# A change to a kernel

A Trainium2 kernel in raw Bass. Each change is traced through the code before it is run; then its result is given, and at the end why.

## The inputs

The reference program's inputs, by name, type and shape:

~~~text
x: float32 [6250, 256]
src: int32 [100000]
dst: int32 [100000]
edge_attr_256: float32 [100000, 256]
edge_attr_64: float32 [100000, 64]
edge_weight: float32 [100000]
L0_gnn_W: float32 [256, 256]
L0_gnn_att_src: float32 [4, 64]
L0_gnn_att_dst: float32 [4, 64]
L0_gnn_bias: float32 [256]
L0_gnn_prelu_a: float32 [1]
L1_gnn_W1: float32 [256, 256]
L1_gnn_b1: float32 [256]
L1_gnn_W2: float32 [256, 256]
L1_gnn_b2: float32 [256]
L1_gnn_gamma: float32 [256]
L1_gnn_beta: float32 [256]
L2_gnn_W: float32 [256, 256]
L2_gnn_b: float32 [256]
L3_gnn_Wq: float32 [256, 256]
L3_gnn_bq: float32 [256]
L3_gnn_Wk: float32 [256, 256]
L3_gnn_bk: float32 [256]
L3_gnn_Wv: float32 [256, 256]
L3_gnn_bv: float32 [256]
L3_gnn_We: float32 [64, 32]
L3_gnn_be: float32 [32]
L3_gnn_Wo: float32 [256, 256]
L3_gnn_bo: float32 [256]
L3_gnn_ln1_g: float32 [256]
L3_gnn_ln1_b: float32 [256]
L3_gnn_ln2_g: float32 [256]
L3_gnn_ln2_b: float32 [256]
L3_gnn_W1: float32 [256, 1024]
L3_gnn_b1: float32 [1024]
L3_gnn_W2: float32 [1024, 256]
L3_gnn_b2: float32 [256]
L3_gnn_alpha: float32 [1]
L3_gnn_beta: float32 [1]
~~~

## The kernel

This version passes the check below. Parts that the changes do not touch are left out, as marked.

~~~python
import numpy as np
from contextlib import ExitStack, contextmanager
import concourse.bass as bass
from concourse import mybir
F32 = mybir.dt.float32
I32 = mybir.dt.int32
BF16 = mybir.dt.bfloat16
ALU = mybir.AluOpType
ACT = mybir.ActivationFunctionType
AX = mybir.AxisListType
P = 128
N = 6250
E = 100000
D = 256
# ... lines 15 to 19 left out
GROUP = 4
RING = 4
STEPS = -(-(EDGE_TILES + NODE_TILES - 1) // (GROUP * RING)) * GROUP * RING
# ... lines 23 to 31 left out
BIG = 1.0e30
# ... lines 33 to 36 left out
    def sem(name):
        held.append(nc.alloc_semaphore(name=name))
        return held[-1]
# ... lines 40 to 44 left out
    def __init__(self, eng, sem, base=0):
        self.eng, self.sem, self.base, self.n = eng, sem, base, 0
    def tick(self, ins):
        ins.then_inc(self.sem, 1)
        self.n += 1
        return ins
# ... lines 51 to 69 left out
def one_ahead(eng, nc, table, top, ahead, now, depth=1):
    def one_pass(it, last):
        steps = None
        if table is not None:
            steps = load_indices(nc, eng, table, it * (RING * GROUP), RING * GROUP, top)
# ... lines 75 to 95 left out
    def sb(name, shape, dt=F32):
        return ctx.enter_context(nc.sbuf_tensor(name, shape, dt))
    def dram(name, shape, dt=F32):
        return nc.dram_tensor(name, shape, dt, kind="Internal").ap()
    k.lane = sb("lane", [P, 1])
    k.iota = sb("iota", [P, P])
    k.ident = sb("ident", [P, P])
# ... lines 103 to 112 left out
    k.psum = ctx.enter_context(nc.psum_tensor("psum", [P, 8, 512], F32))
# ... lines 114 to 152 left out
def transpose_pair(pe, psum_bank, rows, ident, halves=2):
# ... lines 154 to 158 left out
def prepare(nc, k, src, dst, weight, gcn_bias, x, w, att_src, att_dst, bias):
    with ExitStack() as ctx:
        def sb(name, shape, dt=F32):
            return ctx.enter_context(nc.sbuf_tensor(name, shape, dt))
        sem = ctx.enter_context(semaphores(nc))
# ... lines 164 to 195 left out
        link = sb("p_link", [1, 4, STEPS])
# ... lines 197 to 251 left out
        def _(pool):
# ... lines 253 to 265 left out
            pool.dma_start(k.rows_link.rearrange("(o a) s -> o a s", o=1), link[:]).then_inc(tables_stored, 16)
# ... lines 267 to 275 left out
        def _(act):
            act.dma_start(bias_row[:], gcn_bias.partition_broadcast(P)).then_inc(bias_landed, 16)
            act.wait_ge(bias_landed, 16)
            for half in k.gcn[1].rearrange("(h t p) d -> h p t d", h=2, p=P):
                act.dma_start(half, bias_row[:].unsqueeze(1).to_broadcast([P, NT // 2, D])).then_inc(table_out, 16)
            act.wait_ge(zeroed, 1)
            for table in k.gcn[2:]:
                for half in table.rearrange("(h t p) d -> h p t d", h=2, p=P):
                    act.dma_start(half, zero[:].unsqueeze(1).to_broadcast([P, NT // 2, D])).then_inc(table_out, 16)
# ... lines 285 to 424 left out
        def _(pe):
# ... lines 426 to 469 left out
            for it in passes(pe, NODE_PASSES):
                for b in range(PAIRS):
# ... lines 472 to 474 left out
                    transpose_pair(pe, k.psum[:, TURN_BANK + b % BANKS], xin[b], k.ident[:]).then_inc(turned, 1)
# ... lines 476 to 484 left out
def gat_edges(nc, k):
    H = 4
    SB = P // H
# ... lines 488 to 490 left out
    W = D + 2 * H + 1
    T = SB + 1
    NADD = SB + 2
    SETUP = 5
    with ExitStack() as ctx:
        def sb(name, shape, dt=F32):
            return ctx.enter_context(nc.sbuf_tensor(name, shape, dt))
        sem = ctx.enter_context(semaphores(nc))
        idx = [sb(f"e0_idx{u}", [P, SB], I32) for u in range(2)]
        rows = [sb(f"e0_rows{u}", [P, SB, W]) for u in range(2)]
# ... lines 501 to 506 left out
        far = [sb(f"e0_far{u}", [1, 2, H, T]) for u in range(2)]
        logit = sb("e0_logit", [P, H, SB])
        local = sb("e0_local", [P, P])
        links = sb("e0_links", [1, 2, H, SB])
        step_down = sb("e0_step_down", [1, H])
# ... lines 512 to 515 left out
        scale = sb("e0_scale", [P, H])
# ... lines 517 to 531 left out
        def _(sp):
            sp.wait_ge(cleared, SETUP)
            for it in ends_apart(sp, ROUNDS):
                for u in range(2):
# ... lines 536 to 540 left out
                    for a in range(2):
                        at = n * SB if a == 0 else (STEPS - SB) - n * SB
                        for to, row, lo in ((join, a, 1), (gap, 2 + a, 0)):
                            sp.dma_start(to[u][0:1, a, :, lo:lo + SB],
                                         k.rows_link[row:row + 1, bass.ds(at, SB)].unsqueeze(1)
                                         .to_broadcast([1, H, SB])).then_inc(tables_landed[u], 16)
# ... lines 547 to 566 left out
        def _(act):
            for u in range(2):
                act.copy(idx[u][:], k.src_idx[:, u * SB:(u + 1) * SB]).then_inc(idx_ready, 1)
            def weigh(n, u, q):
                for s in range(q * GROUP, (q + 1) * GROUP):
                    for h in range(H // 2, H):
                        at = slice(h * (D // H), (h + 1) * (D // H))
                        ins = act.activation(rows[u][:, s, at], rows[u][:, s, at], ACT.Copy,
                                             scale=rows[u][:, s, D + h:D + h + 1])
                ins.then_inc(half_weighed, 1)
            for it in ends_apart(act, ROUNDS):
                for u in range(2):
                    n = it * 2 + u
                    start = isinstance(it, int) and it == 0 and u == 0
                    for q in range(GB):
                        if not start:
                            if q == 0:
                                act.wait_ge(weight_ready, 2 * n)
# ... lines 585 to 588 left out
                        if q == 5:
                            act.wait_ge(step_ready, n + 1)
                            act.activation(shrink[:], step_down[:], ACT.Exp).then_inc(shrink_ready, 1)
                    act.wait_ge(arg_ready, n + 1)
                    act.activation(k.psum[:, WEIGHT, 0:P], logit[:].rearrange("p h s -> p (h s)"), ACT.Exp
                                   ).then_inc(weight_ready, 1)
                    act.activation(by_step(rows[u][:, :, D:D + H]), logit[:], ACT.Exp).then_inc(weight_ready, 1)
            act.wait_ge(weight_ready, 2 * BLOCKS)
# ... lines 597 to 599 left out
        def _(pe):
# ... lines 601 to 613 left out
            def add_up(n, u, q):
# ... lines 615 to 617 left out
                for s in range(GROUP):
                    pe.wait_ge(added, n * NADD + q * GROUP + s + (3 if q else 1))
# ... lines 620 to 625 left out
            for it in ends_apart(pe, ROUNDS):
                for u in range(2):
# ... lines 628 to 630 left out
                    for q in range(GB):
# ... lines 632 to 637 left out
                        if q == 4:
                            pe.wait_ge(local_ready, n + 1)
                            pe.matmul(k.psum[0:1, TURN, P:2 * P], local[:, P - 1:P], k.ident[:], start=True, stop=True)
                            pe.matmul(k.psum[0:1, TURN, 2 * P:3 * P], local[:, 0:1], k.anti[:], start=True, stop=True
                                      ).then_inc(ends_ready, 1)
                            pe.transpose(k.psum[:, BACK, 0:P], local[:], k.ident[:])
# ... lines 644 to 658 left out
        def _(dve):
            OPS = 13
            dve.sem_inc(spread_ready, RING)
            dve.sem_inc(added, GROUP)
# ... lines 663 to 665 left out
            for u in range(2):
                setup.tick(dve.memset(join[u][:], -BIG))
                setup.tick(dve.memset(far[u][:], -BIG))
            setup.wait()
            assert setup.n == SETUP
            dve.wait_ge(half_cleared, 1)
            def spread_group(n, u, q):
# ... lines 673 to 675 left out
                if q == 0:
                    dve.tensor_scalar(first[u][:], drow[0][:, 0:1], k.lane[:, 0:1], None, ALU.is_equal)
                dve.tensor_scalar(spread[q % 2][:], drow[q % RING][:], k.lane[:, 0:1], None, ALU.is_equal
# ... lines 679 to 684 left out
            def weigh(n, u, q):
                if q == 0:
                    dve.wait_ge(weight_ready, 2 * n + 2)
                at = slice(q * GROUP, (q + 1) * GROUP)
                w = k.psum[:, WEIGHT, 0:P].rearrange("p (h s) -> p s h", h=H)[:, at, 0:H // 2]
                half = rows[u][:, at, 0:D // 2].rearrange("p s (h c) -> p s h c", h=H // 2)
                dve.tensor_tensor(half, half, w.unsqueeze(3).to_broadcast([P, GROUP, H // 2, D // H]), ALU.mult
                                  ).then_inc(weighed, 1)
            def rescale(n, j):
                at = k.acc[:, bass.ds(j, 1), :].rearrange("p o w -> p (o w)")
                dve.wait_ge(added, n * NADD + GROUP)
                dve.tensor_tensor(at[:, 0:D].rearrange("p (h c) -> p h c", h=H),
                                  at[:, 0:D].rearrange("p (h c) -> p h c", h=H),
                                  scale[:].unsqueeze(2).to_broadcast([P, H, D // H]), ALU.mult).then_inc(added, 1)
                dve.tensor_tensor(at[:, D:D + H], at[:, D:D + H], scale[:], ALU.mult).then_inc(added, 1)
            def add_group(n, q, js):
                for s in range(GROUP):
                    st = q * GROUP + s
                    dve.wait_ge(summed, n * SB + st + 1 + 2 * SB)
                    dve.wait_ge(added, n * NADD + 2 + st + GROUP)
                    at = k.acc[:, bass.ds(js[st % 16], 1), :].rearrange("p o w -> p (o w)")
                    dve.tensor_tensor(at, at, k.psum[:, s, 0:W], ALU.add).then_inc(added, 1)
# ... lines 707 to 716 left out
            def local_max(n, it, u, ch):
                dve.wait_ge(turned, n + 1)
                dve.wait_ge(tables_landed[u], (it + 1) * (16 * (H + 4)))
                ch.then(dve.tensor_tensor_scan(local[:], stop[u][:, 0:P], k.psum[:, TURN, 0:P], -BIG,
                                               ALU.add, ALU.max))
                dve.tensor_tensor_scan(local[:, ::-1], stop[u][:, P:0:-1], local[:, ::-1], -BIG, ALU.add, ALU.max
                                       ).then_inc(local_ready, 1)
            def link_steps(n, u, ch):
                dve.wait_ge(ends_ready, n + 1)
                ends = k.psum[0:1, TURN, P:3 * P].rearrange("o (a h s) -> o a h s", a=2, h=H)
                ch.tick(dve.tensor_copy(far[u][:, 0, :, 0], far[1 - u][:, 0, :, SB]))
                ch.then(dve.tensor_copy(far[u][:, :, :, 1:T], ends))
                ch.then(dve.tensor_tensor_scan(far[u][:].rearrange("o a h s -> o (a h s)"),
                                               join[u][:].rearrange("o a h s -> o (a h s)"),
                                               far[u][:].rearrange("o a h s -> o (a h s)"), -BIG, ALU.add, ALU.max))
                dve.tensor_tensor(links[:], far[u][:, :, :, 0:SB], gap[u][:], ALU.add).then_inc(links_ready, 1)
                ch.then(dve.tensor_tensor(step_down[:], far[u][:, 0, :, 0], far[u][:, 1, ::-1, SB], ALU.subtract))
                dve.tensor_scalar(step_down[:], step_down[:], 0.0, None, ALU.min).then_inc(step_ready, 1)
            def find_top(n, u, ch):
                dve.wait_ge(back_ready, n + 1)
                steps = bass.ds(n * SB, SB)
                wide = lambda t: t[:, steps].unsqueeze(1).to_broadcast([P, H, SB])
                per_head = lambda t: t.rearrange("p (h s) -> p h s", h=H)
                ch.tick(dve.tensor_tensor(reach[:, 0], per_head(k.psum[:, BACK, P:2 * P]), wide(k.first_gap), ALU.add))
                ch.tick(dve.tensor_scalar(scale[:], k.psum[:, BACK, 3 * P:3 * P + H], -1.0, first[u][:, 0:1],
# ... lines 742 to 747 left out
                dve.tensor_copy(rows[u][:, :, D + 2 * H:W], k.is_last[:, steps].unsqueeze(2))
            for q in range(GB):
                spread_group(0, 0, q)
            for it in ends_apart(dve, ROUNDS):
                for u in range(2):
# ... lines 753 to 756 left out
                    for q in range(GB):
                        if not start:
                            weigh(n - 1, 1 - u, q)
# ... lines 760 to 777 left out
                        if q == 7:
                            dve.tensor_tensor(logit[:], logit[:], top[:], ALU.subtract).then_inc(arg_ready, 1)
                            ch.then(dve.tensor_scalar(scale[:], scale[:], 1.0, None, ALU.add))
# ... lines 781 to 787 left out
            for q in range(GB):
                weigh(last, 1, q)
# ... lines 790 to 798 left out
def one_hot(dve, k, out, g):
    return dve.tensor_tensor(out[:], k.iota[:].unsqueeze(1).to_broadcast([P, GROUP, P]),
                             k.dloc[:, bass.ds(g * GROUP, GROUP)].unsqueeze(2).to_broadcast([P, GROUP, P]),
# ... lines 802 to 804 left out
def over_tiles(row, width=D):
    return row.unsqueeze(1).to_broadcast([P, 2, width])
# ... lines 807 to 823 left out
    ch.then(dve.scalar_tensor_tensor(out=shift[:], in0=mean_var[:, :, 0], scalar=-1.0, in1=std[:],
                                     op0=ALU.mult, op1=ALU.mult))
def norm_rows(act, out, value, std, shift):
    for t in range(2):
        ins = act.activation(out[:, t, :], value[:, t, :], ACT.Identity, bias=shift[:, t:t + 1], scale=std[:, t:t + 1])
    return ins
def gat_finish(nc, k, x, slope):
    H = 4
    with ExitStack() as ctx:
        def sb(name, shape, dt=F32):
            return ctx.enter_context(nc.sbuf_tensor(name, shape, dt))
        sem = ctx.enter_context(semaphores(nc))
# ... lines 836 to 859 left out
        def per_head(table, m):
            return table[:, bass.ds(2 * m, 2), :].unsqueeze(3).to_broadcast([P, 2, H, D // H])
# ... lines 862 to 877 left out
        def _(act):
            act.wait_ge(diff_ready, 1)
            act.activation(scaled[:], scaled[:], ACT.Exp)
            act.activation(own[:], own[:], ACT.Exp).then_inc(exps_ready, 1)
            act.wait_ge(coef_ready, 1)
            def weigh_own(it, b):
                m = it * PAIRS + b
                act.wait_ge(loads[b], (it + 1) * 32)
                for t in range(2):
                    for h in range(H):
                        at = slice(h * (D // H), (h + 1) * (D // H))
                        ins = act.activation(hin[b][:, t, at], hin[b][:, t, at], ACT.Copy,
                                             scale=own[:, bass.ds(2 * m + t, 1), h])
# ... lines 891 to 894 left out
            def norm(it, b):
                m = it * PAIRS + b
                act.wait_ge(scale_ready, m + 1)
                for t in range(2):
                    ins = act.activation(k.acc[:, bass.ds(2 * m + t, 1), 0:D].rearrange("p o d -> p (o d)"),
                                         y[b][:, t, :], ACT.Identity, bias=shift[b][:, t:t + 1],
                                         scale=std[b][:, t:t + 1])
# ... lines 902 to 904 left out
        def _(dve):
# ... lines 906 to 910 left out
            flag = k.acc[:, :, D + 2 * H:D + 2 * H + 1].to_broadcast([P, NT, H])
# ... lines 912 to 914 left out
            ch.then(dve.tensor_scalar(den[:], flag, -1.0, BIG, ALU.add, ALU.mult))
# ... lines 916 to 928 left out
            def weigh_sums(it, b):
# ... lines 930 to 932 left out
                for t in range(2):
                    a = scaled[:, bass.ds(2 * m + t, 1), :].rearrange("p o h -> p (o h)")
                    ch.tick(dve.tensor_tensor(
                        y[b][:, t].rearrange("p (h c) -> p h c", h=H),
                        k.acc[:, bass.ds(2 * m + t, 1), 0:D].rearrange("p o (h c) -> p (o h) c", h=H),
                        a.unsqueeze(2).to_broadcast([P, H, D // H]), ALU.mult))
# ... lines 939 to 952 left out
            def scale(it, b):
# ... lines 954 to 959 left out
            staged([(1, weigh_sums), (2, scale), (1, combine)])(dve)
def gin_edges(nc, k, src_cols, edge_attr):
# ... lines 962 to 968 left out
    with ExitStack() as ctx:
        def sb(name, shape, dt=F32):
            return ctx.enter_context(nc.sbuf_tensor(name, shape, dt))
        sem = ctx.enter_context(semaphores(nc))
        tile_src = sb("g_tile_src", [P, TILE_COLS], I32)
        idx = sb("g_idx", [P, BATCHES * BATCH * GROUP], I32)
        rows = sb("g_rows", [P, RING_TILES, D])
# ... lines 976 to 982 left out
        src_landed, slots_ready, slot_chain, idx_ready, passed, moved, added, msg_ready = (
            sem(f"g_{n}") for n in ("src_landed", "slots_ready", "slot_chain", "idx_ready", "passed", "moved", "added",
# ... lines 985 to 996 left out
        class Group:
            def __init__(self, r, h, q):
                if q >= ROUND:
                    r, h, q = r + 1, h * -1 + 1, q - ROUND
                self.r, self.q, self.g = r, q, r * ROUND + q
                self.slot = h * (ROUND * GROUP) + q * GROUP
                self.has_tiles = not isinstance(r, int) or self.g < TILE_GROUPS
                self.live = not isinstance(r, int) or self.g < GROUPS
# ... lines 1005 to 1035 left out
        def _(act):
# ... lines 1037 to 1039 left out
            def move_group(at):
                act.wait_ge(attr_landed[at.q % BATCH], (at.r * 2 + at.q // BATCH + 1) * 16)
                act.wait_ge(added, at.g + 1)
                act.copy(flat(k.psum[:, 4 + 2 * (at.q % 2):6 + 2 * (at.q % 2), :]), flat(attr[at.q % BATCH][:])
                         ).then_inc(moved, 1)
            def relu_group(at):
                act.wait_ge(added, at.g + 1 + 2)
# ... lines 1047 to 1056 left out
            for r, h in walk(act):
                for q in range(ROUND):
                    if not Group(r, h, q).live:
# ... lines 1060 to 1068 left out
        def _(dve):
            dve.sem_inc(added, 2)
# ... lines 1071 to 1081 left out
            ch.then(dve.tensor_scalar(by_group(base_at), by_group(k.step_j)[:, :, 0:1].to_broadcast([1, GROUPS, GROUP]),
# ... lines 1083 to 1089 left out
            def add_group(at):
                dve.wait_ge(gathered[at.q], (at.r + 1) * (16 * GROUP))
                dve.wait_ge(moved, at.g + 1)
                dve.tensor_tensor(tiles_of(at), flat(k.psum[:, 4 + 2 * (at.q % 2):6 + 2 * (at.q % 2), :]),
                                  tiles_of(at), ALU.add).then_inc(added, 1)
            def sum_group(at, j):
                dve.wait_ge(summed, at.g + 1 + 2)
                dve.wait_ge(stepped, at.g + 2)
                to = k.acc[:, bass.ds(j, GROUP), :]
                dve.tensor_tensor(to, to, parts[:, at.q % 2 * GROUP:at.q % 2 * GROUP + GROUP, :], ALU.add
# ... lines 1100 to 1102 left out
            for r, h in walk(dve):
                for q in range(ROUND):
                    if not Group(r, h, q).live:
                        continue
                    if Group(r, h, q + 1).live:
# ... lines 1108 to 1114 left out
        def _(pe):
            pe.sem_inc(summed, 2)
            pe.wait_ge(slots_ready, 2)
            for r, h in walk(pe):
                for q in range(ROUND):
                    at = Group(r, h, q)
                    if not at.live:
                        continue
                    if q % 2 == 0:
                        m = load_indices(nc, pe, slot_at, at.g * GROUP, 2 * GROUP, RING_TILES - 1)
                        to = load_indices(nc, pe, part_at, at.g * GROUP, 2 * GROUP, 2 * GROUP - 1)
# ... lines 1126 to 1132 left out
                    for s in range(GROUP):
                        st = q % 2 * GROUP + s
                        pe.matmul(parts[:, bass.ds(to[st], 1), :].rearrange("p o d -> p (o d)"), onehot[q % 2][:, s, :],
# ... lines 1136 to 1139 left out
def turn_pair(pe, bank, rows, ident):
    for h in range(2):
        for t in range(2):
            at = (h * 2 + t) * P
            ins = pe.transpose(bank[:, at:at + P], rows[:, t, h * P:(h + 1) * P], ident)
    return ins
def gin_nodes(nc, k, w1, b1, w2, b2, gamma, beta, w_next):
    with ExitStack() as ctx:
        def sb(name, shape, dt=F32):
            return ctx.enter_context(nc.sbuf_tensor(name, shape, dt))
        sem = ctx.enter_context(semaphores(nc))
# ... lines 1151 to 1240 left out
        def _(pe):
# ... lines 1242 to 1248 left out
            def turn_z(it, b):
                m = it * PAIRS + b
                pe.wait_ge(z_copied, m + 1)
                turn_pair(pe, k.psum[:, Z_BANK], k.acc[:, 2 * m:2 * m + 2, 0:D], k.ident[:]).then_inc(z_turned, 1)
# ... lines 1253 to 1267 left out
            def turn_out(it, b):
# ... lines 1269 to 1271 left out
                turn_pair(pe, k.psum[:, OUT_BANK], out[b], k.ident[:]).then_inc(out_turned, 1)
# ... lines 1273 to 1316 left out
def gcn_edges(nc, k, edge_feat, we):
    with ExitStack() as ctx:
        def sb(name, shape, dt=F32):
            return ctx.enter_context(nc.sbuf_tensor(name, shape, dt))
        sem = ctx.enter_context(semaphores(nc))
        away = sb("c_away", [P, STEPS])
        earlier = sb("c_earlier", [P, P])
# ... lines 1324 to 1327 left out
        before = [sb(f"c_before{b}", [P, GROUP]) for b in range(2)]
# ... lines 1329 to 1331 left out
        update = [sb(f"c_update{q}", [P, GROUP, D]) for q in range(RING)]
# ... lines 1333 to 1375 left out
        def _(dve):
# ... lines 1377 to 1380 left out
            ch.then(dve.tensor_scalar(earlier[:], k.iota[:], k.lane[:, 0:1], None, ALU.is_lt))
            ch.then(dve.tensor_scalar(away[:], away[:], k.lane[:, 0:1], None, ALU.add))
# ... lines 1383 to 1485 left out
def gcn_nodes(nc, k, gamma, beta, wq, wk, wv, bqkv):
    with ExitStack() as ctx:
        def sb(name, shape, dt=F32):
            return ctx.enter_context(nc.sbuf_tensor(name, shape, dt))
        sem = ctx.enter_context(semaphores(nc))
# ... lines 1491 to 1575 left out
        def _(pe):
# ... lines 1577 to 1589 left out
            def turn_xn(it, b):
# ... lines 1591 to 1593 left out
                turn_pair(pe, k.psum[:, b % BANKS], xn[b], k.ident[:]).then_inc(turned, 1)
# ... lines 1595 to 1665 left out
def att_edges(nc, k):
    H = 8
    DH = D // H
    SB = P // H
# ... lines 1670 to 1672 left out
    BUFS = 3
    HOLD = BUFS * GB
    SLOT = 2 * D + H
    W = D + H
    T = SB + 1
# ... lines 1678 to 1686 stand in the diff
        sem = ctx.enter_context(semaphores(nc))
        idx = [sb(f"s3_idx{u}", [P, SB], I32) for u in range(BUFS)]
        rows = [sb(f"s3_rows{u}", [P, SB, SLOT]) for u in range(BUFS)]
        drow = [sb(f"s3_drow{q}", [P, GROUP * P], BF16) for q in range(GB)]
        edge_rows = [sb(f"s3_edge_rows{q}", [P, GROUP * DH]) for q in range(GB)]
# ... lines 1692 to 1696 left out
        logit = [sb(f"s3_logit{u}", [P, H, SB]) for u in range(BUFS)]
        first = [sb(f"s3_first{u}", [P, 1]) for u in range(BUFS)]
        stop = sb("s3_stop", [P, P + 1])
        local = sb("s3_local", [P, P + 2])
        join, far_gap = sb("s3_join", [2, H, T]), sb("s3_far_gap", [4, H, T])
        far, gap = far_gap[0:2], far_gap[2:4]
        select = sb("s3_select", [4, 4, P])
# ... lines 1704 to 1710 stand in the diff
        (tables_landed, cleared, idx_ready, passed, spread_ready, rows_moved, ep_added, looked_up, dotted,
         reduced, logit_ready, turned, scanned, local_ready, ends_ready, far_chain, far_ready, back_ready, topped,
         arg_ready, weight_ready, pool_weighed, act_weighed, off_ready, apart_ready, onehot_ready, summed, added) = (
             sem(f"s3_{n}") for n in (
                 "tables_landed", "cleared", "idx_ready", "passed", "spread_ready", "rows_moved", "ep_added",
# ... lines 1716 to 1725 stand in the diff
                yield n
            with long_loop(eng, 0, (BLOCKS - 4) // BUFS) as it:
                for c in range(BUFS):
                    yield Block(it, c)
            for n in range(BLOCKS - 2, BLOCKS + 2):
# ... lines 1731 to 1734 left out
        class Group:
            def __init__(self, n, q, by=0):
                q += by
                self.q = q % GB
                shift = q // GB
                if isinstance(n, int):
                    n += shift
                    self.n, self.u, self.turn = n, n % BUFS, n // BUFS
                    self.live = 0 <= n < BLOCKS
                else:
                    c = n.c + 2 + shift
                    self.n, self.u, self.turn = n.it * BUFS + c, c % BUFS, n.it + c // BUFS
                    self.live = True
                self.g = self.n * GB + self.q
                self.slot = self.u * GB + self.q
                self.b = (self.u * GB + self.q) % 2
                self.steps = slice(self.q * GROUP, (self.q + 1) * GROUP)
# ... lines 1752 to 1754 left out
        def _(sp):
            sp.wait_ge(cleared, SETUP)
# ... lines 1757 to 1764 left out
            def load_tables(at):
                wait_if_any(sp, back_ready, at.n)
                sp.dma_start(stop[:], k.rows_stop[bass.ds(at.n * SB, SB), :].unsqueeze(0)
                             .to_broadcast([H, SB, P + 1])).then_inc(tables_landed, 16)
                for a in range(2):
                    begin = at.n * SB if a == 0 else (STEPS - SB) - at.n * SB
                    for to, row, lo in ((join, a, 1), (gap, 2 + a, 0)):
                        sp.dma_start(to[a:a + 1, :, lo:lo + SB],
                                     k.rows_link[row:row + 1, bass.ds(begin, SB)].unsqueeze(1)
                                     .to_broadcast([1, H, SB])).then_inc(tables_landed, 16)
# ... lines 1775 to 1777 left out
            for n in periods(sp):
                for q in range(GB):
                    ahead = Group(n, q, GB)
                    if ahead.live:
                        load_dst(ahead)
                        load_rows(ahead)
                    if q == 2 and Group(n, q).live:
                        load_tables(Group(n, 0))
        @block.gpsimd
        def _(pool):
# ... lines 1788 to 1797 left out
            def weigh(at):
                pool.wait_ge(weight_ready, 2 * at.n + 2)
                mine = rows[at.u][:, at.steps, D:D + ON_POOL * DH].rearrange("p s (h c) -> p s h c", h=ON_POOL)
                w = rows[at.u][:, at.steps, 2 * D:2 * D + ON_POOL]
                pool.tensor_tensor(mine, mine, w.unsqueeze(3).to_broadcast([P, GROUP, ON_POOL, DH]), ALU.mult
                                   ).then_inc(pool_weighed, 1)
            for q in range(GB):
                gather(Group(0, q))
            for n in periods(pool):
                for q in range(GB):
                    if Group(n, q, LEAD).live:
                        gather(Group(n, q, LEAD))
                    if Group(n, q, -WEIGH).live:
                        weigh(Group(n, q, -WEIGH))
        @block.scalar
        def _(act):
            act.wait_ge(cleared, SETUP)
            for u in range(2):
                act.copy(idx[u][:], k.src_idx[:, u * SB:(u + 1) * SB]).then_inc(idx_ready, 1)
            def spread_group(at):
# ... lines 1818 to 1822 left out
                if at.q == 0:
                    act.activation(first[at.u][:], off[:, 0:1], ACT.Relu, bias=one[:, 0:1], scale=-1.0)
                act.activation(spread[at.b][:], off[:], ACT.Relu, bias=one[:, 0:1], scale=-1.0
                               ).then_inc(spread_ready, 1)
            def move_rows(at):
                act.wait_ge(rows_landed[at.q], (at.n + 1) * 16)
                wait_if_any(act, ep_added, at.g)
                act.copy(k.psum[:, EP, 0:GROUP * DH], edge_rows[at.q][:]).then_inc(rows_moved, 1)
            def part(at):
                wait_if_any(act, onehot_ready, at.g)
                for s in range(GROUP):
                    ins = act.activation(apart[:, s, :], k.iota[:], ACT.Abs,
                                         bias=k.dloc[:, bass.ds(at.g * GROUP + s, 1)], scale=-1.0)
                ins.then_inc(apart_ready, 1)
            def mark(at):
                wait_if_any(act, summed, (at.g - 1) * GROUP)
                act.wait_ge(apart_ready, at.g + 1)
                act.activation(flat(onehot[at.b][:]), flat(apart[:]), ACT.Relu, bias=one[:, 0:1], scale=-1.0
                               ).then_inc(onehot_ready, 1)
# ... lines 1842 to 1848 stand in the diff
            def expo(at):
# ... lines 1850 to 1856 stand in the diff
            for q in range(2):
                spread_group(Group(0, q))
            move_rows(Group(0, 0))
            for n in periods(act):
                for q in range(GB):
                    if Group(n, q, 2).live:
                        spread_group(Group(n, q, 2))
                    at = Group(n, q, -WEIGH)
                    if at.live:
                        part(at)
                    if q == 2 and block_before(n, 1).live:
                        expo(block_before(n, 1))
                    if at.live:
                        weigh(at)
                    if Group(n, q, 1).live:
                        move_rows(Group(n, q, 1))
                    if at.live:
                        mark(at)
                    if q == 2 and block_before(n, -2).live:
                        next_index(block_before(n, -2))
        @block.tensor
        def _(pe):
            pe.wait_ge(cleared, SETUP)
# ... lines 1880 to 1883 left out
                for s in range(GROUP):
                    ins = pe.matmul(k.psum[:, LOOK + s // 2, (s % 2) * D:(s % 2 + 1) * D],
                                    spread[at.b][:, s * P:(s + 1) * P],
                                    k.q[:, bass.ds(j[s], 1), :].rearrange("p o d -> p (o d)"), start=True, stop=True)
                ins.then_inc(looked_up, 1)
# ... lines 1889 to 1894 stand in the diff
                        wait_if_any(pe, added, (at.n - 1) * NADD + 2 + (GB - 1) * GROUP + s + 1)
                    else:
                        pe.wait_ge(added, at.n * NADD + 2 + (at.q - 1) * GROUP + s + 1)
                    pe.matmul(k.psum[:, s, 0:W], onehot[at.b][:, s, :], rows[at.u][:, at.q * GROUP + s, D:SLOT],
                              start=True, stop=True).then_inc(summed, 1)
            def turn(at):
                pe.wait_ge(logit_ready, at.n + 1)
                pe.transpose(link[:, 0:P], logit[at.u][:].rearrange("p h s -> p (h s)"), k.ident[:]).then_inc(turned, 1)
            def ends(at):
                pe.wait_ge(local_ready, at.n + 1)
                pe.transpose(link[:, P:2 * P], local[:, 1:P + 1], k.ident[:])
                pe.matmul(link[0:2, 3 * P:4 * P], local[:, P:P + 2], k.ident[:], start=True, stop=False)
                pe.matmul(link[0:2, 3 * P:4 * P], local[:, 0:2], anti[:], start=False, stop=True).then_inc(ends_ready, 1)
            def hand_back(at):
                pe.wait_ge(far_ready, at.n + 1)
                steps = bass.ds(at.n * SB, SB)
                wide = lambda t: t[:, steps].unsqueeze(1).to_broadcast([P, H, SB])
                per_head = lambda t: t.rearrange("p (h s) -> p h s", h=H)
                fwd, back = per_head(link[:, 2 * P:3 * P]), per_head(link[:, 3 * P:4 * P])
                pe.matmul(fwd, select[:, 0, :], far_gap[:, :, 0:SB], start=True, stop=False)
                pe.matmul(fwd, ident16[:], wide(k.first_gap), start=False, stop=True)
                pe.matmul(back, select[:, 1, :], far_gap[:, ::-1, SB - 1::-1], start=True, stop=False)
                pe.matmul(back, ident16[:], wide(k.last_gap), start=False, stop=True)
                pe.matmul(link[:, 0:H], select[:, 2, :], far_gap[:, :, 0], start=True, stop=False)
                pe.matmul(link[:, 0:H], select[:, 3, :], far_gap[:, ::-1, SB], start=False, stop=True
                          ).then_inc(back_ready, 1)
            look_up(Group(0, 0))
            for n in periods(pe):
                for q in range(GB):
                    done = block_before(n, 1)
                    if q == 0 and done.live:
                        ends(done)
                    if Group(n, q, 1).live:
                        look_up(Group(n, q, 1))
                    if Group(n, q, -SUM).live:
                        add_up(Group(n, q, -SUM))
                    if q == 0 and done.live:
                        hand_back(done)
                    if q == GB - 1 and Group(n, q).live:
                        turn(Group(n, q))
        @block.vector
        def _(dve):
            ch = Chain(dve, cleared)
            ch.tick(dve.memset(k.acc[:, 0:1, 0:D], 0.0))
            ch.tick(dve.memset(k.shared[:, :, D:W], 0.0))
            ch.tick(dve.memset(one[:], 1.0))
# ... lines 1941 to 1946 stand in the diff
            for a in range(4):
                ch.tick(dve.tensor_scalar(is_row[:, a:a + 1], k.lane[0:4, :], float(a), None, ALU.is_equal))
            ch.wait()
            ch.tick(dve.tensor_scalar(select[:, 2, :], k.iota[0:4, :], 0.0, is_row[:, 0:1], ALU.mult, ALU.add))
# ... lines 1951 to 1954 left out
            assert ch.n == SETUP
            def keys(at):
                return rows[at.u][:, at.steps, 0:D]
            def add_features(at):
                dve.wait_ge(gathered[at.slot], (at.turn + 1) * (16 * GROUP))
                dve.wait_ge(rows_moved, at.g + 1)
                to = keys(at).rearrange("p s (h c) -> p s h c", h=H)
                ep = k.psum[:, EP, 0:GROUP * DH].rearrange("p (s c) -> p s c", s=GROUP)
                dve.tensor_tensor(to, to, ep.unsqueeze(2).to_broadcast([P, GROUP, H, DH]), ALU.add).then_inc(ep_added, 1)
# ... lines 1964 to 1968 left out
            def reduce_heads(at):
                dve.wait_ge(dotted, at.g + 1)
                dve.tensor_reduce(logit[at.u][:, :, at.steps].rearrange("p h s -> p s h"),
                                  keys(at).rearrange("p s (h c) -> p s h c", h=H), AX.X, ALU.add).then_inc(reduced, 1)
            def finish_logits(at):
                dve.wait_ge(reduced, at.g + 1)
                w = k.weight[:, bass.ds(at.n * SB, SB)].unsqueeze(1).to_broadcast([P, H, SB])
                dve.scalar_tensor_tensor(out=logit[at.u][:], in0=logit[at.u][:], scalar=float(DH) ** -0.5, in1=w,
                                         op0=ALU.mult, op1=ALU.mult).then_inc(logit_ready, 1)
            def scan_on(at):
                dve.wait_ge(turned, at.n + 1)
                dve.wait_ge(tables_landed, (at.n + 1) * (16 * TABLES))
                dve.tensor_tensor_scan(local[:, 1:P + 1], stop[:, 0:P], link[:, 0:P], -BIG, ALU.add, ALU.max
                                       ).then_inc(scanned, 1)
            def scan_back(at):
                dve.wait_ge(scanned, at.n + 1)
# ... lines 1985 to 2000 stand in the diff
                dve.tensor_reduce(top[:].rearrange("p h s -> p (h s)"),
                                  link[:, P:4 * P].rearrange("p (a f) -> p f a", a=3), AX.X, ALU.max
                                  ).then_inc(topped, 1)
                dve.tensor_scalar(step_down[:], link[:, 0:H], 0.0, first[at.u][:, 0:1], ALU.min, ALU.mult)
# ... lines 2005 to 2010 stand in the diff
                to = sums_of(j)
                dve.wait_ge(weight_ready, 2 * at.n + 2)
# ... lines 2013 to 2020 stand in the diff
                st = at.q * GROUP + s
                dve.wait_ge(summed, at.g * GROUP + s + 1)
                dve.wait_ge(added, at.n * NADD + 2 + st)
                to = sums_of(j[s])
                dve.scalar_tensor_tensor(out=to, in0=to, scalar=k.keep[:, bass.ds(at.g * GROUP + s, 1)],
                                         in1=k.psum[:, s, 0:W], op0=ALU.mult, op1=ALU.add).then_inc(added, 1)
            for n in periods(dve):
                for q in range(GB):
                    at, done, sums = Group(n, q), block_before(n, 1), Group(n, q, -ADD)
                    j = None
                    if sums.live:
                        j = load_indices(nc, dve, k.step_j, sums.g * GROUP, GROUP, NODE_TILES - 1)
                    if at.live:
                        add_features(at)
                    if q == 0 and done.live:
                        scan_on(done)
                    if sums.live and sums.q == 0:
                        rescale(sums, j[0])
                    add_step(sums, 0, j)
                    if q == 0 and done.live:
                        scan_back(done)
                    if at.live:
                        times_query(at)
                    if q == 0 and done.live:
                        carry_on(done)
                    add_step(sums, 1, j)
                    if at.live:
                        reduce_heads(at)
                    if q == 1 and done.live:
                        find_top(done)
                    add_step(sums, 2, j)
                    if q == 0 and done.live:
                        take_ends(done)
                    if q == 1 and done.live:
                        below_top(done)
                    if q == GB - 1 and at.live:
                        finish_logits(at)
# ... lines 2058 to 2063 stand in the diff
    NF = FF // P
    with ExitStack() as ctx:
        def sb(name, shape, dt=F32):
            return ctx.enter_context(nc.sbuf_tensor(name, shape, dt))
        sem = ctx.enter_context(semaphores(nc))
# ... lines 2069 to 2113 left out
        def _(pool):
            pool.wait_ge(share_ready, 1)
            def average(it, b):
                m = it * PAIRS + b
                pool.wait_ge(avg_turned, m + 1)
                for t in range(2):
                    w = share[:, bass.ds(2 * m + t, 1), :].rearrange("p o h -> p (o h)")
                    ins = pool.tensor_tensor(
                        avg[b % 3][:, t].rearrange("p (h c) -> p h c", h=H),
                        k.acc[:, bass.ds(2 * m + t, 1), 0:D].rearrange("p o (h c) -> p (o h) c", h=H),
                        w.unsqueeze(2).to_broadcast([P, H, D // H]), ALU.mult)
# ... lines 2125 to 2160 left out
        def _(pe):
# ... lines 2162 to 2186 left out
            def turn_avg(it, b):
# ... lines 2188 to 2190 left out
                turn_pair(pe, k.psum[:, AVG_BANK], avg[b % 3], k.ident[:]).then_inc(avg_turned, 1)
# ... lines 2192 to 2201 left out
            def turn_xn(it, b):
# ... lines 2203 to 2205 left out
                turn_pair(pe, k.psum[:, XN_BANK], y[b], k.ident[:]).then_inc(xn_turned, 1)
# ... lines 2207 to 2262 left out
def build(nc, a, out):
    with ExitStack() as ctx:
# ... lines 2265 to 2267 left out
        with scope("acc", [P, NT, D + 9]) as k.acc:
            with scope("is_last", [P, STEPS]) as k.is_last, scope("anti", [P, P]) as k.anti:
# ... lines 2270 to 2290 left out
def layout(i):
# ... lines 2292 to 2295 left out
    def column(name):
        return np.ascontiguousarray(i[name].reshape(-1, P).T)
    return {
        "x": padded(i["x"], NP, 0), "src": index("src", 0), "dst": index("dst", DST_PAD),
        "src_cols": np.ascontiguousarray(index("src", 0)[:TILE_COLS].T),
        "weight": index("edge_weight", 0), "edge_attr": padded(i["edge_attr_256"], EA_TILES * P, 0),
        "edge_feat": np.ascontiguousarray(padded(i["edge_attr_64"], EA_TILES * P, 0).T),
# ... lines 2303 to 2326 left out
~~~

## The check

Each version is built for the chip and then run in the instruction-level simulator with its race detector on. The run must end, and the outputs must be finite and agree with the reference within bounds. A version can fail by a data race, a semaphore race, a deadlock, NaN or inf, wrong values, a read of memory that it has not written, or a refusal by the build. The simulator fills memory that was never written with NaN and refuses most reads of bytes that still belong to an earlier tile.

## Change 1, to the kernel above

~~~diff
--- before.py
+++ after.py
@@ -1678,9 +1678,9 @@
     NADD = SB + 2
     LEAD = 4
     WEIGH, SUM, ADD = 6, 7, 8
-    ON_POOL = 5
+    ON_POOL, ON_ACT = 4, 5
     LOOK, EP, LINK = 4, 6, 7
-    SETUP = 18
+    SETUP = 19
     with ExitStack() as ctx:
         def sb(name, shape, dt=F32):
             return ctx.enter_context(nc.sbuf_tensor(name, shape, dt))
@@ -1704,7 +1704,7 @@
         is_row = sb("s3_is_row", [4, 4])
         anti, ident16 = sb("s3_anti", [P, P]), sb("s3_ident16", [P, P], BF16)
         top = sb("s3_top", [P, H, SB])
-        step_down, scale = sb("s3_step_down", [P, H]), sb("s3_scale", [P, H])
+        step_down = sb("s3_step_down", [P, H])
         gathered = [sem(f"s3_gathered{q}") for q in range(HOLD)]
         drow_landed = [sem(f"s3_drow_landed{q}") for q in range(GB)]
         rows_landed = [sem(f"s3_rows_landed{q}") for q in range(GB)]
@@ -1716,10 +1716,13 @@
                  "looked_up", "dotted", "reduced", "logit_ready", "turned", "scanned", "local_ready", "ends_ready",
                  "far_chain", "far_ready", "back_ready", "topped", "arg_ready", "weight_ready", "pool_weighed",
                  "act_weighed", "off_ready", "apart_ready", "onehot_ready", "summed", "added"))
+        dve_weighed = sem("s3_dve_weighed")
         block = ctx.enter_context(nc.Block())
         dloc_rows = k.rows_dloc.rearrange("(o s) l -> o (s l)", o=1)
         by_step = lambda t: t.rearrange("p s h -> p h s")
         link = k.psum[:, LINK, :]
+        scale = k.psum[:, EP, P:P + H]
+        ends_in = k.psum[0:2, EP, 2 * P:2 * P + H * T].rearrange("a (h s) -> a h s", h=H)
         TABLES = 5
         def periods(eng):
             for n in (0, 1):
@@ -1842,7 +1845,7 @@
             def weigh(at):
                 act.wait_ge(weight_ready, 2 * at.n + 2)
                 for s in range(at.q * GROUP, (at.q + 1) * GROUP):
-                    for h in range(ON_POOL, H):
+                    for h in range(ON_ACT, H):
                         mine = rows[at.u][:, s, D + h * DH:D + (h + 1) * DH]
                         ins = act.activation(mine, mine, ACT.Copy, scale=rows[at.u][:, s, 2 * D + h:2 * D + h + 1])
                 ins.then_inc(act_weighed, 1)
@@ -1850,7 +1853,7 @@
                 act.wait_ge(arg_ready, at.n + 1)
                 act.activation(by_step(rows[at.u][:, :, 2 * D:SLOT]), logit[at.u][:], ACT.Exp
                                ).then_inc(weight_ready, 1)
-                act.activation(scale[:], step_down[:], ACT.Exp).then_inc(weight_ready, 1)
+                act.activation(scale, step_down[:], ACT.Exp).then_inc(weight_ready, 1)
             def next_index(at):
                 wait_if_any(act, reduced, (at.n - 2) * GB)
                 act.copy(idx[at.u][:], k.src_idx[:, bass.ds(at.n * SB, SB)]).then_inc(idx_ready, 1)
@@ -1889,6 +1892,7 @@
             def add_up(at):
                 pe.wait_ge(pool_weighed, at.g + 1)
                 pe.wait_ge(act_weighed, at.g + 1)
+                pe.wait_ge(dve_weighed, at.g + 1)
                 pe.wait_ge(onehot_ready, at.g + 1)
                 for s in range(GROUP):
                     if at.q == 0:
@@ -1941,6 +1945,7 @@
             ch.tick(dve.tensor_scalar(minus_lane[:], k.lane[:], -1.0, None, ALU.mult))
             ch.tick(dve.memset(join[:], -BIG))
             ch.tick(dve.memset(far_gap[:], -BIG))
+            ch.tick(dve.memset(ends_in, -BIG))
             ch.tick(dve.memset(local[:], 0.0))
             ch.tick(dve.tensor_scalar(anti[:], k.iota[:], k.lane[:, 0:1], float(P - 1), ALU.add, ALU.is_equal))
             ch.tick(dve.tensor_copy(ident16[:], k.ident[:]))
@@ -1985,16 +1990,16 @@
                 dve.tensor_tensor_scan(local[:, P:0:-1], stop[:, P:0:-1], local[:, P:0:-1], -BIG, ALU.add, ALU.max
                                        ).then_inc(local_ready, 1)
             def carry_on(at):
-                dve.tensor_copy(far[0:1, :, 0], far[0:1, :, SB]).then_inc(far_chain, 1)
+                dve.tensor_copy(ends_in[0:1, :, 0], far[0:1, :, SB]).then_inc(far_chain, 1)
             def take_ends(at):
                 dve.wait_ge(ends_ready, at.n + 1)
                 dve.wait_ge(far_chain, 2 * at.n + 1)
-                dve.tensor_copy(far[:, :, 1:T], link[0:2, 3 * P:4 * P].rearrange("a (h s) -> a h s", h=H)
+                dve.tensor_copy(ends_in[:, :, 1:T], link[0:2, 3 * P:4 * P].rearrange("a (h s) -> a h s", h=H)
                                 ).then_inc(far_chain, 1)
             def link_steps(at):
                 dve.wait_ge(far_chain, 2 * at.n + 2)
                 dve.tensor_tensor_scan(far[:].rearrange("a h s -> a (h s)"), join[:].rearrange("a h s -> a (h s)"),
-                                       far[:].rearrange("a h s -> a (h s)"), -BIG, ALU.add, ALU.max
+                                       ends_in.rearrange("a h s -> a (h s)"), -BIG, ALU.add, ALU.max
                                        ).then_inc(far_ready, 1)
             def find_top(at):
                 dve.wait_ge(back_ready, at.n + 1)
@@ -2005,6 +2010,12 @@
             def below_top(at):
                 dve.wait_ge(topped, at.n + 1)
                 dve.tensor_tensor(logit[at.u][:], logit[at.u][:], top[:], ALU.subtract).then_inc(arg_ready, 1)
+            def weigh(at):
+                dve.wait_ge(weight_ready, 2 * at.n + 2)
+                mine = rows[at.u][:, at.steps, D + ON_POOL * DH:D + ON_ACT * DH].rearrange("p s (h c) -> p s h c", c=DH)
+                w = rows[at.u][:, at.steps, 2 * D + ON_POOL:2 * D + ON_ACT]
+                dve.tensor_tensor(mine, mine, w.unsqueeze(3).to_broadcast([P, GROUP, ON_ACT - ON_POOL, DH]), ALU.mult
+                                  ).then_inc(dve_weighed, 1)
             def sums_of(j):
                 return k.acc[:, bass.ds(j, 1), :].rearrange("p o w -> p (o w)")
             def rescale(at, j):
@@ -2013,8 +2024,8 @@
                 wait_if_any(dve, added, at.n * NADD)
                 dve.tensor_tensor(to[:, 0:D].rearrange("p (h c) -> p h c", h=H),
                                   to[:, 0:D].rearrange("p (h c) -> p h c", h=H),
-                                  scale[:].unsqueeze(2).to_broadcast([P, H, DH]), ALU.mult).then_inc(added, 1)
-                dve.tensor_tensor(to[:, D:W], to[:, D:W], scale[:], ALU.mult).then_inc(added, 1)
+                                  scale.unsqueeze(2).to_broadcast([P, H, DH]), ALU.mult).then_inc(added, 1)
+                dve.tensor_tensor(to[:, D:W], to[:, D:W], scale, ALU.mult).then_inc(added, 1)
             def add_step(at, s, j):
                 if not at.live:
                     return
@@ -2058,6 +2069,8 @@
                     if q == 0 and done.live:
                         link_steps(done)
                     add_step(sums, 3, j)
+                    if Group(n, q, -WEIGH).live:
+                        weigh(Group(n, q, -WEIGH))
 def att_nodes(nc, k, wo, w1, w2, b1, rows, mixes, out_dram):
     H = 8
     FF = 1024
~~~

### Trace

1. Diff, hunk by hunk.
 - `ON_POOL` goes 5→4 and `ON_ACT = 5` is new: Pool keeps heads 0–3, VectorE takes head 4, ScalarE keeps 5–7. `SETUP` 18→19.
 - SBUF `s3_scale` is dropped.
 - Semaphore `dve_weighed` is new. `scale` becomes `k.psum[:, EP, P:P + H]`, and `ends_in` becomes `k.psum[0:2, EP, 2*P:2*P + H*T]`; `EP` is bank 6.
 - ScalarE `weigh` starts at `ON_ACT`; `expo` writes `scale` in PSUM.
 - `add_up` waits for `dve_weighed`.
 - Setup gains a memset of `ends_in`.
 - `carry_on` and `take_ends` write `ends_in`; `link_steps` scans from `ends_in` into `far`.
 - VectorE `weigh` is new; `rescale` reads the PSUM `scale`; the main loop calls `weigh` at the end of each trip.

2. Shapes. H=8, so DH=32, SB=16, T=17, W=264. The slices of GROUP=4 steps make GB=4. Bank 6 holds edge rows in columns 0–127 (`GROUP * DH` = 128), `scale` in 128–135 and `ends_in` in 256–391 (8·17=136). 392 ≤ 512, so no bytes overlap.

3. Setup count. Is 19 matched? One `ch.tick` is added and `SETUP` rises by one; `assert ch.n == SETUP` still holds. ScalarE, TensorE and SP are printed waiting for `cleared` SETUP, so ScalarE cannot write bank 6 during the memset.

4. Operand legality. `link_steps` has `join` in SBUF and `ends_in` in PSUM, hence one PSUM tensor input. `rescale` has `k.acc` and the PSUM `scale`. `take_ends` reads PSUM bank 7 and writes fp32 to PSUM bank 6. ScalarE writes fp32 to PSUM. All of these are allowed. GpSimd's `weigh` touches only `rows`.

5. Head split. Pool covers columns D to D+128, VectorE D+128 to D+160, ScalarE D+160 onwards; weights are at 2D+0..3, 2D+4 and 2D+5..7. These are disjoint and complete. VectorE `mine` is [P,4,1,32] and its broadcast weight matches. The weight is written by `expo`, whose first increment comes from that write; the wait is 2n+2, the count after both increments of block n. `add_up` then waits for `dve_weighed` g+1, one increment per group.

6. Does the new wait deadlock? Take slot t, block 1, q=2. VectorE `weigh(Group(0,0))` waits for weight_ready 2. ScalarE reaches `expo(0)` at q=2 and waits for arg_ready 1, which VectorE gave in q=1 through `below_top`. Before `expo`, ScalarE runs `spread_group(t+2)` and `part`, whose shown waits concern earlier groups (the head of `spread_group` is left out). TensorE `add_up(t-7)` needs `weigh(t-7)`, issued by VectorE in slot t-1; VectorE `add_step(t-8)` needs `add_up` from TensorE slot t-1. The lags 6, 7, 8 go strictly forward, so no cycle shows.

7. Values of the link scan. Previously `far` was scanned in place; `far[1,:,0]` had been -BIG from the memset. Now `ends_in[1,:,0]` stays -BIG from setup, `ends_in[0,:,0]` is written by `carry_on`, and columns 1..16 by `take_ends`. Every element is written before the first scan. `link_steps` waits far_chain 2n+2, after both copies. `carry_on(n)` overwriting what `link_steps(n-1)` read follows far_ready → `hand_back` → back_ready → `find_top(n-1)`. That chain also covers `far`.

8. Bytes of `scale`. `expo(n-1)` waits for arg_ready n, raised by `below_top(n-1)` in q=1 of block n. `rescale(n-2)` runs earlier, in q=0 of block n, and reads the old value. Its own reads need weight_ready 2n'+2. The bytes are used in the old sequence.

9. Who else uses bank 6? ScalarE `move_rows`: `act.copy(k.psum[:, EP, 0:GROUP * DH], ...)`, on all 128 partitions. VectorE `add_features` reads it. Before the change those were the shown users, alternating: `move_rows(g)` waits ep_added g, and `add_features(g)` waits rows_moved g+1. Question: are the new users held apart from ScalarE's by anything? The Trainium skill's page on PSUM says that two engines on the same bank and 32-partition quadrant at once collide, even at disjoint columns and even for reads, and that hardware does not arbitrate. Disjoint bytes in step 2 are therefore not enough.

10. Block 2, q=0, slot t=8. VectorE `add_features(8)` raises ep_added to 9. ScalarE in slot 8 reaches `move_rows(Group(n, q, 1))`, group 9, whose waits are rows_landed and ep_added 9; both can now be met. VectorE proceeds to `scan_on(1)`, then `rescale(0)`, which reads `scale` in bank 6 on all partitions. `rescale` waits for weight_ready and `added`, neither raised by `move_rows(9)`. VectorE waits for rows_moved 10 only at `add_features(9)`, in the next slot. `move_rows(9)` in turn does not wait for `added`. The ScalarE write and the VectorE read are unordered on one bank and all quadrants.

11. Earlier instances. Block 1, q=0: `add_features(4)` raises ep_added 5, freeing `move_rows(5)`; afterwards `carry_on(0)` writes `ends_in` on partition 0 in bank 6, then `take_ends(0)` and `link_steps(0)`. None waits for rows_moved 6, and `move_rows(5)` waits for none of them. Unordered again, in quadrant 0.

12. The opposite direction. In q=2 of block 1, ScalarE `expo(0)` writes `scale` after arg_ready 1. VectorE in that slot runs `add_features(6)`, reading bank 6 after rows_moved 7, which was raised by `move_rows(6)` in ScalarE slot 5. Nothing makes `expo` wait for ep_added 7. A third unordered pair.

13. Would program order hide these? ScalarE and VectorE are separate streams, and each pair lacks a semaphore path in both directions. The other banks shown keep a handshake, for example `summed`/`added` for banks 0–3, and logit_ready, local_ready, far_ready and back_ready among those for bank 7. Bank 6 loses that property with this change.

14. Weighing. Setup, operands, head split, deadlock and byte order close. The unordered ScalarE/VectorE accesses to bank 6 arise from block 1 on and recur each block. The forecast is a data race in the form of a PSUM bank conflict, most plainly `move_rows` against `carry_on`, `rescale` or `link_steps`. The remaining doubt is whether the detector judges by bank or only by bytes; by bytes alone the version should pass.

Verdict before the run: it fails with a data race (chance of passing: 22 in 100).

### Result

The version failed with a data race.

~~~text
PsumBankConflict: PSUM bank conflict (core 0): DVE WRITE(psum) and the earlier Activation WRITE(psum) both use PSUM bank 6, partitions 0-31, and nothing orders them: the earlier instruction is Activation instruction #3555 and engine DVE is only synchronized with Activation instructions through #3552.
Prior Instruction I-23524 : ACT TensorCopy wait:S[s3_ep_added]>=5 out=[dt.float32@psum_set+3072:[[4096, 128], [1, 128]]] in=[dt.float32@s3_edge_rows1_set:[[128, 128], [1, 128]]]  update:S[s3_rows_moved]++1
Current Instruction I-26837 : DVE TensorCopy out=[dt.float32@psum_set+3328:[[4096, 1], [17, 8]]] in=[dt.float32@s3_far_gap_set+16:[[136, 1], [17, 8]]]  update:S[s3_far_chain]++1
~~~

## Trying a fix

Step 11 found this: ACT waiting ep_added>=5 is `move_rows(5)`, and the unordered DVE copy at psum+3328 is `carry_on(0)`, both in bank 6. The repair tried here uses waits covering this pair and the pairs of steps 10 and 12, while keeping both PSUM tiles.

~~~diff
--- before.py
+++ after.py
@@ -1869,4 +1869,6 @@
                         part(at)
                     if q == 2 and block_before(n, 1).live:
+                        if Group(n, q).live:
+                            act.wait_ge(ep_added, Group(n, q).g + 1)
                         expo(block_before(n, 1))
                     if at.live:
@@ -2046,4 +2048,6 @@
                     if q == 0 and done.live:
                         scan_on(done)
+                    if q == 0 and done.live and at.live:
+                        dve.wait_ge(rows_moved, at.g + 2)
                     if sums.live and sums.q == 0:
                         rescale(sums, j[0])
~~~

The VectorE wait puts `move_rows(g+1)` before `rescale` and the link operations; `move_rows(g+2)` already waits for the following `add_features`. The ScalarE wait puts `add_features` before `expo`, and the next `rows_moved` holds back VectorE. Both waits ask only for work already due in that slot. The risk is a cycle through left-out waits, or a second fault behind this one; both look unlikely. Chance of passing: 86 in 100.

The patched version passed the check.

The run confirms that the reported conflict is gone and that neither wait deadlocks in the simulator; the patched version was not run on a chip. This is a cure: real order replaces chance in bank 6. No run tested either wait alone. VectorE's `rescale` and link work give up their overlap with `move_rows`, and `expo` gives up its overlap with `add_features`. Returning both buffers to SBUF would be another place to mend, but it was not run and would take back that part of the change.

## Why change 1 failed

The rule that decides is the one by bank and 32-partition quadrant, from the Trainium skill's PSUM page; disjoint bytes do not satisfy it. Before the change, `far` and `scale` lay in SBUF, and `rows_moved` with `ep_added` ordered the shown users of bank 6. On a chip (not run), an overlap in time would raise `PSUM_COLLISION`; by that page, two colliding writes, as in the reported pair, are mostly dropped, and a colliding read mostly returns wrong data.

The trace in hindsight. Steps 9 and 11 decided it and hold: the first set the bank rule against the disjoint columns of step 2, the second named the reported pair. The result settles step 14's doubt: the detector judges by bank and partitions. The `rescale` pair of step 10 and the `expo` pair of step 12 were not reported, since the run stopped first; they stay likely, and no run showed them alone. The patched version keeps both buffers in bank 6 and adds two waits: the VectorE wait covers the pairs of steps 10 and 11, and the ScalarE wait covers the pair of step 12. Step 12's "Nothing makes" rested partly on the left-out head of `spread_group`, and GB=4 in step 2 on a left-out line.

To carry over. When a change moves a small buffer into spare columns of a PSUM bank, list every engine that touches that bank in the same quadrants and check that a semaphore orders each pair on different engines, because disjoint columns do not separate them.
